# A change to a kernel

A Trainium2 kernel in raw Bass. Each change is traced through the code before it is run; then its result is given, and at the end why.

## The inputs

From the reference program:

~~~python
kernel_name = 'mk_gnn_preln_d4_gnn_r8_0139c0'
~~~

The reference program's inputs, by name, type and shape:

~~~text
x: float32 [12500, 64]
src: int32 [212500]
dst: int32 [212500]
edge_attr_16: float32 [212500, 16]
edge_attr_64: float32 [212500, 64]
L0_gnn_We_w: float32 [64, 64]
L0_gnn_We_b: float32 [64]
L0_gnn_eps: float32 [1, 1]
L0_gnn_W1: float32 [64, 128]
L0_gnn_b1: float32 [128]
L0_gnn_W2: float32 [128, 64]
L0_gnn_b2: float32 [64]
L1_gnn_W_m1: float32 [144, 64]
L1_gnn_b_m1: float32 [64]
L1_gnn_W_m2: float32 [64, 64]
L1_gnn_b_m2: float32 [64]
L1_gnn_W_u1: float32 [128, 64]
L1_gnn_b_u1: float32 [64]
L1_gnn_W_u2: float32 [64, 64]
L1_gnn_b_u2: float32 [64]
L1_gnn_gamma: float32 [64]
L1_gnn_beta: float32 [64]
L2_gnn_theta_w: float32 [64, 64]
L2_gnn_theta_b: float32 [64]
L2_gnn_phi_w: float32 [64, 64]
L2_gnn_phi_b: float32 [64]
L3_gnn_ws0: float32 [64, 128]
L3_gnn_wn0: float32 [64, 128]
L3_gnn_b0: float32 [128]
L3_gnn_ws1: float32 [128, 128]
L3_gnn_wn1: float32 [128, 128]
L3_gnn_b1: float32 [128]
L3_gnn_ws2: float32 [128, 64]
L3_gnn_wn2: float32 [128, 64]
L3_gnn_b2: float32 [64]
~~~

## The kernel

This version passes the check below. Parts that the changes do not touch are left out, as marked.

~~~python
import numpy as np
import concourse.bass as bass
from concourse import mybir
from contextlib import ExitStack
N = 12500
E = 212500
D = 64
H = 128
P = 128
LN_EPS = 1e-5
U = 16
HALF = U // 2
NT = -(-E // (P * U)) * U
# ... lines 14 to 21 left out
CHUNKS = -(-N // P)
ROWS = CHUNKS * P
COLS = ROWS + P
C7 = 7
NLOOP = CHUNKS // C7
NC = C7 * P
NF = C7 * D
# ... lines 29 to 45 left out
def gnn(nc, x_in, src_in, dst_in, next_in, dstrow_in, prevrow_in, ea_in, ef_in, pack_in, out):
    ctx = ExitStack()
    with ctx:
        def sb(name, shape, dt=F32):
            return ctx.enter_context(nc.sbuf_tensor(name, shape, dt))
        def sem(name):
            return ctx.enter_context(nc.semaphore(name))
        widths = [D, D, D, D, H, D]
        table = [nc.dram_tensor(f"table{k}", (ROWS, w), F32).ap() for k, w in enumerate(widths)]
        table_nm = [t.rearrange("(p c) f -> p (c f)", p=P) for t in table]
# ... lines 56 to 62 left out
        agg = sb("agg", [P, COLS])
        big = sb("big", [P, COLS])
        x_nm = sb("x_nm", [P, CHUNKS * D])
        h_nm = sb("h_nm", [P, CHUNKS * D])
# ... lines 67 to 80 left out
        AR = 7168
        arena = sb("arena", [P, AR])
        PS = ctx.enter_context(nc.psum_tensor("PS", [P, 8 * 512], F32))
# ... lines 84 to 93 left out
        def bank(b, n=512, o=0, rows=P):
            return PS[0:rows, b * 512 + o:b * 512 + o + n]
        def n3(ap):
            return ap.rearrange("p (c f) -> p c f", c=C7)
        msg_f, rest, S_f = arena[:, 0:U * H], arena[:, U * D:AR - U * P], arena[:, AR - U * P:AR]
        S = S_f.rearrange("p (t w) -> p t w", t=U)
        gathered = [sem(f"gathered{j}") for j in range(U)]
        phase = sem("phase")
        phases = dict(sp=0, act=0, pool=0, dve=0, pe=0)
# ... lines 103 to 109 left out
        for k in range(2):
            landed_before.append([n + FULL + (j < TAIL) for j, n in enumerate(landed_before[-1])])
# ... lines 112 to 120 left out
        PL0, PL1, PL2, PL3a, PL3b, PL3c = (Pass(k, n, r) for k, (n, r) in enumerate(
            [("l0", P), ("l1", D + 1), ("l2", D), ("l3a", D), ("l3b", H), ("l3c", D)]))
# ... lines 123 to 133 left out
        row_f = arena[:, U * H:AR - U * P]
        row_msg = row_f[:, 0:2 * H].rearrange("p (h f) -> p h f", h=2)
        row_S = row_f[:, 2 * H:2 * H + 2 * P].rearrange("p (h w) -> p h w", h=2)
        row_at = {who: row_f[0:1, 4 * P + k * P:5 * P + k * P].bitcast(I32).rearrange("p (h r) -> p h r", h=2)
                  for k, who in enumerate(("sp", "act"))}
        rows_of = {"sp": range(0, QROWS), "act": range(QROWS, P)}
        row_engine = {"sp": mybir.EngineType.SP, "act": mybir.EngineType.Activation}
        row_idx_in = {who: [sem(f"{who}_row_idx_in{h}") for h in range(2)] for who in ("sp", "act")}
# ... lines 142 to 220 left out
        def dve_add(dve, ps, b, i, js, first=0):
            for j in js:
                dve.wait_ge(ps.summed, i * U + j + 1 + U)
                dve.wait_ge(ps.added, i * U + j + 4)
                win = agg[0:ps.rows, bass.ds(b[first + j], P)]
                dve.tensor_tensor(out=win, in0=acc_slot(j, ps.rows), in1=win, op=ALU.add).then_inc(ps.added, 1)
# ... lines 227 to 259 left out
        win = big[:, 0:U * D].rearrange("p (t f) -> p t f", t=U)
        rel_all = big[:, U * D:U * D + HALF * P].bitcast(BF16).rearrange("p (h e) -> p h e", h=2)
        gap = big[:, 2 * U * P:2 * U * P + 4 * P]
        ST = big[:, 3 * U * P:3 * U * P + HALF * P].rearrange("p (t e) -> p t e", t=HALF)
        neg_col = w("index")
        relrow_f = h_nm[:, 2 * NT + NT // 2:3 * NT].bitcast(BF16)
        mask_f = h_nm[:, 2 * NT:2 * NT + NT // 2].bitcast(BF16)
# ... lines 267 to 270 left out
        class Stage:
            def __init__(self, name, on=None, turns=NLOOP, **steps):
                self.steps = {who: names.split() for who, names in steps.items()}
                on = on or {}
                self.sem = {who: on[who].sem[who] if who in on else sem(f"{name}_{who}") for who in steps}
                self.base = {who: on[who].end[who] if who in on else 0 for who in steps}
                self.end = {who: self.base[who] + (turns + 1) * len(names) for who, names in self.steps.items()}
                self.told = {who: 0 for who in steps}
            def start(self, eng, who):
                if who in self.sem:
                    eng.sem_inc(self.sem[who], len(self.steps[who]))
            def done(self, ins, who, name):
                names = self.steps[who]
                assert names[self.told[who] % len(names)] == name, (who, name)
                self.told[who] += 1
                ins.then_inc(self.sem[who], 1)
            def after(self, eng, i, *whos):
                for what in whos:
                    who, name = what.rstrip("<").split(".")
                    k = len(self.steps[who])
                    ahead = 0 if what.endswith("<") else k
                    eng.wait_ge(self.sem[who], i * k + self.base[who] + ahead + self.steps[who].index(name) + 1)
        def skewed(eng, who, stages, body, count=NLOOP):
            n = len(stages)
            for stage in stages:
                stage.start(eng, who)
            for k in range(n - 1):
                body(k, *(k - j >= 0 for j in range(n)))
            with eng.Fori(n - 1, count) as k:
                body(k, *[True] * n)
            for k in range(count, count + n - 1):
                body(k, *(k - j < count for j in range(n)))
            barrier(eng, who)
        NORM = "{0}sum {0}centred {0}sumsq {0}var {0}rstd {0}normed"
        AX0 = Stage("ax0", turns=NLOOP // 2, dve=NORM.format("") + " tab", act="squared std")
        AX1 = Stage("ax1", turns=NLOOP // 2, dve=NORM.format("") + " tab", act="squared std", sp="stored")
        AY = Stage("ay", turns=NLOOP // 2, pe="HT0 HT1", act="hT0 hT1")
        BX = Stage("bx", pe="Z O", act="zT", dve="bias x", pool="zero")
        BY = Stage("by", pe="HT TAB", act="squared std hT tab", dve=NORM.format(""), pool="h", sp="stored")
        C0 = Stage("c0", pe="H1T RU", act="hc hc2 agT h1T h1T2 rT rT2", pool="zero hb", on=dict(pe=AY, act=AX0))
        C1 = Stage("c1", pe="O", act="vsquared vstd", dve="v0 v " + NORM.format("v"), pool="scaled shifted x",
                   on=dict(act=AX1, dve=AX0))
        CY = Stage("cy", act="squared std", dve="sum centred sumsq var rstd normed2 normed", on=dict(act=AY, dve=AX1))
        CT = Stage("ct", pe="HT THPH", act="hT hT2 tab", dve="diff", sp="stored")
# ... lines 315 to 325 stand in the diff
        tb2_f = arena[:, AR - NC:AR]
        tb2 = tb2_f.rearrange("p (h c f) -> p h c f", h=2, c=C7)
        hc, xc, sq, hs, tb, vv = (n3(a) for a in (hc_f, xc_f, sq_f, hs_f, tb_f, v_f))
# ... lines 329 to 334 stand in the diff
        def ncol(i):
            return bass.ds(i * NC, NC)
        NA = C7 // 2 * P + P
        NB = NC - NA
        OA = NA // P * D
        (c_hc, c_uT, c_r, c_xc_f, c_sq_f, c_hs_f, c_hT, c_tb_f, c_v_f, c_vn_f, c_h1, c_xv_f, c_sv_f, c_hb_f, c_deg
         ) = carve(NF, NC, NA, NF, NF, NF, NA, NF, NF, NF, NA, NF, NF, NF, P)
        c_xc, c_sq, c_hs, c_tb, c_v, c_vn, c_xv, c_sv, c_hb = (
            n3(a) for a in (c_xc_f, c_sq_f, c_hs_f, c_tb_f, c_v_f, c_vn_f, c_xv_f, c_sv_f, c_hb_f))
# ... lines 344 to 346 left out
        def halves():
            return [(0, 512), (512, NC)]
# ... lines 349 to 352 left out
        def _(sp):
            sp.dma_start(W[:, :], pack_in).then_inc(s_load_x, 16)
            sp.dma_start(x_nm[:, :], x_in).then_inc(s_load_x, 16)
            sp.dma_start(src_idx[:, 0:NT], src_in).then_inc(s_load, 16)
            sp.dma_start(base[:, 0:NT], dst_in[0:1, :]).then_inc(s_load, 16)
            for k, a in enumerate((dst_in, next_in, dstrow_in, prevrow_in, dst_in[0:1, :].to_broadcast([P, NT]))):
                sp.dma_start(big[:, k * NT:(k + 1) * NT].bitcast(I32), a).then_inc(s_load, 16)
            barrier(sp, "sp")
            def store_loop(lp, what, src, dst, n, count=NLOOP):
                with sp.Fori(0, count) as i:
                    lp.after(sp, i, what)
# ... lines 364 to 370 stand in the diff
            barrier(sp, "sp")
            def attributes_in(i, h):
                sp.wait_ge(PL0.summed, i * U + (h + 1) * HALF)
                sp.dma_start(ea_f[:, h * HALF * D:(h + 1) * HALF * D],
                             ea_in[bass.ds((i * 2 + h) * P, P), :]).then_inc(ea_in_sem[h], 16)
                sp.dma_start(ef[0:16, h, :], ef_in[:, bass.ds((i * 2 + h) * HALF * P, HALF * P)]
                             ).then_inc(ef_in_sem[h], 16)
            def terms_out(i, h):
                sp.wait_ge(ew_sb, i * 2 + h + 3)
# ... lines 380 to 394 left out
            sp.dma_start(dst_dram[ROWS:ROWS + P, :], agg[:, ROWS:ROWS + D]).then_inc(s_mask, 16)
# ... lines 396 to 406 left out
            with sp.Fori(0, NLOOP) as i:
                BY.after(sp, i, "act.tab")
                sp.dma_start(table_nm[1][:, nf(i)], tb2_f[:, 0:NF]).then_inc(s_tab[BY], 16)
                sp.dma_start(dst_rows[:, bass.ds(i * C7, C7), :], n3(tb2_f[:, NF:2 * NF])).then_inc(s_tab[BY], 16)
                sp.wait_ge(s_tab[BY], i * 32 + 32)
                sp.sem_inc(BY.sem["sp"], 1)
# ... lines 413 to 439 left out
            sp.dma_start(deg_dram[0:1, :], agg[D:D + 1, 0:ROWS]).then_inc(s_load, 16)
            sp.wait_ge(s_load, 8 * 16)
            sp.dma_start(c_deg[0:CHUNKS, :], deg_dram[0, :].rearrange("(c p) -> c p", p=P)).then_inc(s_load, 16)
            store_loop(CT, "act.tab", c_tb_f, table_nm[2], NF)
# ... lines 444 to 457 left out
            store_loop(DY, "dve.normed", hs_f, table_nm[3], NF)
            barrier(sp, "sp")
            def idx_pass(ps):
                idx_in(sp, ps, 0, 0)
                idx_in(sp, ps, 0, 1)
                row_numbers_in(sp, "sp", 0, 0)
                row_numbers_in(sp, "sp", 1, 1)
                with sp.Fori(0, QUADS) as q:
                    for h in range(2):
                        row_turn(sp, ps, "sp", q, h,
                                 lambda c: next_idx_summed(sp, ps, q * 4 + h * 2 + c // 2, c % 2))
# ... lines 469 to 478 stand in the diff
                GX.after(sp, i, "dve.x")
                sp.dma_start(out[:, nf(i)], x_nm[:, nf(i)]).then_inc(out_stored, 16)
            sp.wait_ge(out_stored, 16 * NLOOP)
            barrier(sp, "sp")
        @block.gpsimd
        def _(pool):
            pool.memset(src_idx[:, NT:NT + U], 0).then_inc(s_zero, 1)
            pool.memset(base[:, NT:NT + HALF], 0).then_inc(s_zero, 1)
            pool.memset(rel[:, NT:NT + HALF], 0.0).then_inc(s_zero, 1)
            pool.memset(rel_end[:, NT:NT + HALF], 0.0).then_inc(s_zero, 1)
            pool.wait_ge(s_zero, 4)
            pool.memset(agg[D:P, :], 0.0).then_inc(s_zero, 1)
            pool.memset(agg[0:D, ROWS:COLS], 0.0).then_inc(s_zero, 1)
            pool.wait_ge(s_zero, 6)
            barrier(pool, "pool")
            def keep_h(stage, i):
                stage.after(pool, i, "pool.h<", "dve.normed")
                stage.done(pool.tensor_copy(h_nm[:, nf(i)], hs_f), "pool", "h")
            def zeros(stage, i, *consumers):
                stage.after(pool, i, *consumers)
                stage.done(pool.tensor_copy(agg[:, ncol(i)], w("zero").to_broadcast([P, NC])), "pool", "zero")
            barrier(pool, "pool")
            def loop_b(k, x, y):
                if x:
                    zeros(BX, k, "pe.Z")
                if y:
                    keep_h(BY, k - 1)
            def zero_loop(stage, *consumers):
                stage.start(pool, "pool")
                with pool.Fori(0, NLOOP) as i:
                    zeros(stage, i, *consumers)
                barrier(pool, "pool")
            pool_gathers(pool, PL0, PL0.used, 1)
            barrier(pool, "pool")
            skewed(pool, "pool", (BX, BY), loop_b)
            pool_gathers(pool, PL1, PL1.used, 4)
            barrier(pool, "pool")
            def on_pool(stage, i, name, ins):
                stage.done(ins, "pool", name)
                stage.after(pool, i, "pool." + name)
            def spread_row(name):
                return w(name).rearrange("p (c f) -> p c f", c=1).to_broadcast([P, C7, D])
            def loop_c(k, x, v, y, t):
                n = k - 1
                if x:
                    C0.after(pool, k, "act.agT")
                    C0.done(pool.tensor_copy(agg[0:D, ncol(k)], w("zero")[0:D].to_broadcast([D, NC])), "pool", "zero")
                if v:
                    C1.after(pool, n, "dve.vnormed")
                    on_pool(C1, n, "scaled", pool.tensor_tensor(c_vn, c_vn, spread_row("gamma"), ALU.mult))
                    on_pool(C1, n, "shifted", pool.tensor_tensor(c_vn, c_vn, spread_row("beta"), ALU.add))
                    on_pool(C1, n, "x", pool.tensor_tensor(x_nm[:, nf(n)], c_vn_f, x_nm[:, nf(n)], ALU.add))
                if x:
                    if v:
                        C1.after(pool, n, "dve.v")
                    C0.done(pool.tensor_tensor(c_hb, n3(h_nm[:, nf(k)]), spread_row("bu2"), ALU.add), "pool", "hb")
            skewed(pool, "pool", (C0, C1, CY, CT), loop_c)
            pool_gathers(pool, PL2, PL2.used, 1)
            barrier(pool, "pool")
# ... lines 538 to 547 stand in the diff
        @block.scalar
        def _(act):
            def copy(lp, i, name, dst, src, *waits, func=ACT.Copy, **kw):
                lp.after(act, i, *waits)
                lp.done(act.activation(dst, src, func, **kw), "act", name)
            def norm_parts(lp, i, pre=""):
                copy(lp, i, pre + "squared", sq_f, xc_f, f"dve.{pre}centred", func=ACT.Square)
                copy(lp, i, pre + "std", stat[:, 3], stat[:, 2], f"dve.{pre}var", func=ACT.Sqrt)
            barrier(act, "act")
            def loop_a(k, x, y):
                if x:
                    for h, lp in enumerate((AX0, AX1)):
                        copy(lp, k, "squared", a_sq[:, h], a_xc[:, h], "dve.centred", func=ACT.Square)
                    copy(AX0, k, "std", stat[:, 3], stat[:, 2], "dve.var", func=ACT.Sqrt)
                    copy(AX1, k, "std", stat1[:, 3], stat1[:, 2], "dve.var", func=ACT.Sqrt)
                if y:
                    for h in range(2):
                        copy(AY, k - 1, f"hT{h}", agg[0:D, ncol((k - 1) * 2 + h)], bank(2 * h, NC, rows=D),
                             f"pe.HT{h}", scale=one_eps[0:D, :])
            AX0.start(act, "act")
            skewed(act, "act", (AX1, AY), loop_a, NLOOP // 2)
# ... lines 569 to 577 left out
            def loop_b(k, x, y):
                m = k - 1
                if y:
                    copy(BY, m, "squared", sq_f, xc_f, "dve.centred", func=ACT.Square)
                    copy(BY, m, "std", stat[:, 3], stat[:, 2], "dve.var", func=ACT.Sqrt)
                if x:
                    copy(BX, k, "zT", zT, bank(2, NC), "pe.Z", "pe.O<", func=ACT.Relu, bias=w("b1"))
                if y:
                    copy(BY, m, "hT", hT[0:D], bank(5, NC, rows=D), "pe.HT", "pe.TAB<")
                    copy(BY, m, "tab", tb2.rearrange("p h c f -> p c h f"),
                         bank(0, NC).rearrange("p (c h f) -> p c h f", c=C7, h=2), "pe.TAB", "sp.stored<")
            skewed(act, "act", (BX, BY), loop_b)
            act.sem_inc(spread, 2)
            act.sem_inc(relued, 2)
            def spread_tiles(i, g):
# ... lines 593 to 599 left out
                act.activation(ST[:, g % 2 * 4:g % 2 * 4 + 4, :], gap.rearrange("p (t e) -> p t e", t=4), ACT.Relu,
                               bias=1.0, scale=-1.0).then_inc(spread, 1)
            def relu_sums(i, g):
                act.wait_ge(PL1.used, i * 4 + g + 5)
                act.wait_ge(PL1.summed, i * U + 4 * g + 4)
                act.activation(msg1[:, 4 * g:4 * g + 4, 0:D],
                               pre[:, g % 2, :].rearrange("p (t f) -> p t f", t=4), ACT.Relu).then_inc(relued, 1)
# ... lines 607 to 623 left out
            def split_copy(lp, i, name, dst, b, *waits, **kw):
                copy(lp, i, name, dst[:, 0:NB], bank(b, NB), *waits, **kw)
                if "bias" in kw:
                    kw = dict(kw, bias=kw["bias"][0:D])
                copy(lp, i, name + "2", dst[0:D, NB:NA], bank(b, NA - NB, NB, D), **kw)
            def loop_c(k, x, v, y, t):
                n, m, r = k - 1, k - 2, k - 3
                if x:
                    hk = n3(h_nm[:, nf(k)])
                    copy(C0, k, "hc", n3(c_hc)[:, 0::2, :], hk[:, 0:NA // P, :], "pe.H1T<")
                    copy(C0, k, "hc2", n3(c_hc)[:, 1::2, :], hk[:, NA // P:C7, :])
                    copy(C0, k, "agT", c_uT[0:D + 1], agg[0:D + 1, ncol(k)], "pe.RU<")
                if t:
                    split_copy(CT, r, "hT", c_hT, 3, "pe.HT", "pe.THPH<")
                if x:
                    split_copy(C0, k, "h1T", c_h1, 2, "pe.H1T", "pe.RU<")
                if v:
                    copy(C1, n, "vsquared", c_sv_f, c_xv_f, "dve.vcentred", func=ACT.Square)
                if y:
                    copy(CY, m, "squared", c_sq_f, c_xc_f, "dve.centred", func=ACT.Square)
                if x:
                    if v:
                        C1.after(act, n, "pe.O")
                    split_copy(C0, k, "rT", c_r, 4, "pe.RU", func=ACT.Relu, bias=w("bu1"))
                if v:
                    copy(C1, n, "vstd", stat1[:, 3], stat1[:, 2], "dve.vvar", func=ACT.Sqrt)
                if t:
                    copy(CT, r, "tab", c_tb, n3(bank(0, NC))[:, :, 0:D], "pe.THPH", "sp.stored<", "dve.diff<")
                if y:
                    copy(CY, m, "std", stat[:, 3], stat[:, 2], "dve.var", func=ACT.Sqrt)
            skewed(act, "act", (C0, C1, CY, CT), loop_c)
# ... lines 655 to 663 left out
            def loop_d(k, x, y, z):
                m = k - 1
                if x:
                    copy(DX, k, "aggc", aggc[0:D], agg[0:D, ncol(k)], "pe.T<", func=ACT.Identity, bias=w("thb"))
                if y:
                    copy(DY, m, "squared", sq_f, xc_f, "dve.centred", func=ACT.Square)
                if z:
                    DY.after(act, m - 1, "pe.SELF")
                    copy(DZ, m - 1, "self", big[:, ncol(m - 1)], bank(4, NC))
                if y:
                    copy(DY, m, "std", stat[:, 3], stat[:, 2], "dve.var", func=ACT.Sqrt)
                    copy(DY, m, "hT", hT[0:D], bank(2, NC, rows=D), "pe.HT", "pe.SELF<")
            def row_pass(ps):
                row_numbers_in(act, "act", 0, 0)
                row_numbers_in(act, "act", 1, 1)
                with act.Fori(0, QUADS) as q:
                    for h in range(2):
                        row_turn(act, ps, "act", q, h)
                row_numbers_done(act, ps, "act")
# ... lines 683 to 711 stand in the diff
                copy(GX, i, "aggc", aggc[0:D], agg[0:D, ncol(i)], "pe.T<")
            barrier(act, "act")
        @block.vector
        def _(dve):
            count = [0]
            def setup(ins):
                count[0] += 1
                ins.then_inc(s_setup, 1)
                dve.wait_ge(s_setup, count[0])
            def chain(lp, i, name, ins):
                lp.done(ins, "dve", name)
                lp.after(dve, i, "dve." + name)
            def norm_centre(lp, i, src, pre="", xc=xc, stat=stat):
                chain(lp, i, pre + "sum", dve.reduce_sum(stat[:, 0], src, AX.X))
                chain(lp, i, pre + "centred", dve.scalar_tensor_tensor(
                    out=xc, in0=stat[:, 0].to_broadcast([P, C7, D]), scalar=-1.0 / D, in1=src, op0=ALU.mult,
                    op1=ALU.add))
            def norm_var(lp, i, pre="", sq=sq, stat=stat):
                lp.after(dve, i, f"act.{pre}squared")
                chain(lp, i, pre + "sumsq", dve.reduce_sum(stat[:, 1], sq, AX.X))
                chain(lp, i, pre + "var", dve.tensor_scalar(stat[:, 2], stat[:, 1], 1.0 / D, LN_EPS, ALU.mult, ALU.add))
            def norm_scale(lp, i, dst, pre="", relu=True, xc=xc, stat=stat):
                rstd = stat[:, 1]
                lp.after(dve, i, f"act.{pre}std")
                chain(lp, i, pre + "rstd", dve.reciprocal(rstd, stat[:, 3]))
                if relu:
                    ins = dve.scalar_tensor_tensor(out=dst, in0=xc, scalar=0.0, in1=rstd.to_broadcast([P, C7, D]),
                                                   op0=ALU.max, op1=ALU.mult)
                else:
                    ins = dve.tensor_tensor(dst, xc, rstd.to_broadcast([P, C7, D]), ALU.mult)
                chain(lp, i, pre + "normed", ins)
            def bcast(name, n=D):
                return w(name).rearrange("p (c f) -> p c f", c=1).to_broadcast([P, C7, n])
            dve.wait_ge(s_load_x, 2 * 16)
            setup(dve.tensor_scalar(one_eps[:, :], w("eps"), 1.0, None, ALU.add))
            barrier(dve, "dve")
            AX0.start(dve, "dve")
            AX1.start(dve, "dve")
            with dve.Fori(0, NLOOP // 2) as k:
                two = [(h, lp, st, n3(x_nm[:, nf(k * 2 + h)])) for h, lp, st in ((0, AX0, stat), (1, AX1, stat1))]
# ... lines 752 to 758 left out
                for h, lp, _, _ in two:
                    AX1.after(dve, k, "sp.stored<")
                    chain(lp, k, "tab", dve.tensor_tensor(a_tb[:, h], a_hs[:, h], bcast("we_b"), ALU.add))
            dve.wait_ge(s_load, 7 * 16)
            dst, nxt, dstrow, prevrow, base_b = (big[:, k * NT:(k + 1) * NT].bitcast(I32) for k in range(5))
            f0, f1 = big[:, 5 * NT:6 * NT], big[:, 6 * NT:7 * NT]
            rel_f, m_f = h_nm[:, 0:NT], h_nm[:, NT:2 * NT]
            hi_i, lo_i = f0.bitcast(I32), f1.bitcast(I32)
            setup(dve.tensor_scalar(hi_i, src_idx[:, 0:NT], 7, None, ALU.logical_shift_right))
            setup(dve.tensor_scalar(lo_i, src_idx[:, 0:NT], P - 1, None, ALU.bitwise_and))
            setup(dve.scalar_tensor_tensor(out=src_idx[:, 0:NT], in0=lo_i, scalar=float(CHUNKS), in1=hi_i,
                                           op0=ALU.mult, op1=ALU.add))
# ... lines 771 to 783 left out
            def row_sums_pass(ps):
# ... lines 785 to 797 left out
                def row_add(q, h, done):
                    b = dve_bases(bass.ds(q * 2 + ROW_AT + h, 1))
                    dve.wait_ge(rows_summed[h], q + ps.turns + 2)
                    dve.wait_ge(ps.added, done + 4)
                    win = agg[0:ps.rows, bass.ds(b[0], P)]
                    dve.tensor_tensor(out=win, in0=bank(4 + h, P, 0, ps.rows), in1=win, op=ALU.add
# ... lines 804 to 807 left out
                def quad(q, first):
                    regular(q * 4, range(U))
                    if not first:
                        row_add(q - 1, 1, q * 4 * U + U)
                    regular(q * 4 + 1, range(U), None if first else row_is_in(q - 1, 1))
# ... lines 813 to 831 left out
            setup(dve.scalar_tensor_tensor(out=rel_f, in0=rel_f, scalar=1.0, in1=m_f, op0=ALU.add, op1=ALU.mult))
            setup(dve.tensor_scalar(rel_end[:, 0:NT], rel_f, -1.0, None, ALU.add))
            setup(dve.tensor_tensor(m_f, dstrow, prevrow, ALU.is_equal))
            setup(dve.tensor_scalar(m_f, m_f, -0.5, 3.3895313892515355e38, ALU.add, ALU.mult))
# ... lines 836 to 842 left out
            def loop_b(k, x, y):
                m = k - 1
                if y:
                    norm_centre(BY, m, n3(x_nm[:, nf(m)]))
                    norm_var(BY, m)
                    BY.after(dve, m, "pe.HT<", "pool.h<")
                    norm_scale(BY, m, hs)
                if x:
                    xk = x_nm[:, nf(k)]
                    chain(BX, k, "bias", dve.tensor_tensor(n3(xk), n3(xk), bcast("b2"), ALU.add))
                    BX.after(dve, k, "pe.O")
                    chain(BX, k, "x", dve.tensor_tensor(xk, bank(4, NF), xk, ALU.add))
            skewed(dve, "dve", (BX, BY), loop_b)
# ... lines 856 to 875 left out
            def edge_sums(i, g):
# ... lines 877 to 880 left out
                dve.tensor_tensor(pre[:, g % 2, :], bank(4 + g % 2, 4 * D),
                                  ewl[:, g // 2, (g % 2) * 4 * D:(g % 2 + 1) * 4 * D], ALU.add).then_inc(pre_ew, 1)
# ... lines 883 to 885 left out
                dve.tensor_tensor(pre[:, g % 2, :], pre[:, g % 2, :],
                                  msg_f[:, 4 * g * D:4 * (g + 1) * D], ALU.add).then_inc(PL1.used, 1)
# ... lines 888 to 891 left out
            def loop_c(k, x, v, y, t):
                n, m, r = k - 1, k - 2, k - 3
                vst, yst = stat1, stat
                if v:
                    C1.after(dve, n, "pe.O")
                    C0.after(dve, n, "pool.hb")
                    C1.done(dve.tensor_tensor(c_v_f[:, 0:OA], bank(6, OA), c_hb_f[:, 0:OA], ALU.add), "dve", "v0")
                    chain(C1, n, "v", dve.tensor_tensor(c_v_f[:, OA:NF], bank(5, NF - OA), c_hb_f[:, OA:NF], ALU.add))
                    norm_centre(C1, n, c_v, "v", xc=c_xv, stat=vst)
                if y:
                    C1.after(dve, m, "pool.x")
                    norm_centre(CY, m, n3(x_nm[:, nf(m)]), xc=c_xc, stat=yst)
                if v:
                    norm_var(C1, n, "v", sq=c_sv, stat=vst)
                if y:
                    CY.after(dve, m, "act.squared")
                    chain(CY, m, "sumsq", dve.reduce_sum(yst[:, 1], c_sq, AX.X))
                if v:
                    C1.after(dve, n, "pool.x<")
                    norm_scale(C1, n, c_vn, "v", relu=False, xc=c_xv, stat=vst)
                if y:
                    chain(CY, m, "var", dve.tensor_scalar(yst[:, 2], yst[:, 1], 1.0 / D, LN_EPS, ALU.mult, ALU.add))
                if t:
                    CT.after(dve, r, "act.tab")
                    chain(CT, r, "diff", dve.tensor_tensor(n3(h_nm[:, nf(r)]), n3(bank(0, NC))[:, :, D:2 * D],
                                                           c_tb, ALU.subtract))
                if y:
                    if t:
                        CT.after(dve, r, "pe.HT")
                    rstd = yst[:, 1]
                    CY.after(dve, m, "act.std")
                    chain(CY, m, "rstd", dve.reciprocal(rstd, yst[:, 3]))
                    for name, at, own in (("normed2", slice(1, C7, 2), slice(NA // P, C7)),
                                          ("normed", slice(0, C7, 2), slice(0, NA // P))):
                        CY.done(dve.scalar_tensor_tensor(
# ... lines 927 to 930 left out
            skewed(dve, "dve", (C0, C1, CY, CT), loop_c)
# ... lines 932 to 934 left out
            setup(dve.tensor_tensor(w("thb"), w("thb"), w("phb"), ALU.add))
# ... lines 936 to 953 left out
            def loop_d(k, x, y):
                m = k - 1
                if y:
                    norm_centre(DY, m, n3(x_nm[:, nf(m)]))
                if x:
                    chain(DX, k, "zero", dve.memset(kept, 0.0))
                if y:
                    norm_var(DY, m)
                    DY.after(dve, m, "pe.HT<", "sp.stored<")
                    norm_scale(DY, m, hs)
                if x:
                    xk = x_nm[:, nf(k)]
                    DX.after(dve, k, "pe.T")
                    chain(DX, k, "y", dve.tensor_tensor(v_f, bank(0, NF), h_nm[:, nf(k)], ALU.add))
                    chain(DX, k, "keep", dve.scalar_tensor_tensor(
                        out=hc, in0=vv, scalar=0.0, in1=no_in[:, bass.ds(k * C7, C7), :].to_broadcast([P, C7, D]),
                        op0=ALU.mult, op1=ALU.is_equal))
                    hold(dve)
# ... lines 972 to 1003 stand in the diff
                GX.after(dve, i, "pe.T")
                chain(GX, i, "mean", dve.tensor_tensor(
                    vv, n3(bank(0, NF)), rdeg[:, bass.ds(i * C7, C7), :].to_broadcast([P, C7, D]), ALU.mult))
                chain(GX, i, "sum", dve.tensor_tensor(v_f, v_f, h_nm[:, nf(i)], ALU.add))
                chain(GX, i, "x", dve.scalar_tensor_tensor(out=x_nm[:, nf(i)], in0=v_f, scalar=0.0, in1=x_nm[:, nf(i)],
                                                           op0=ALU.max, op1=ALU.add))
            barrier(dve, "dve")
        @block.tensor
        def _(pe):
            def mm(out_, lhsT, rhs, start=True, stop=True):
                return pe.matmul(out_, lhsT, rhs, start=start, stop=stop)
            def transposes(dst_bank, src3, rows_in, cols_in):
                hold(pe)
                for c in range(C7):
                    last = pe.transpose(bank(dst_bank, rows_in, c * rows_in, cols_in), src3(c),
                                        w("ident")[0:rows_in, 0:rows_in])
                return last
            barrier(pe, "pe")
            AY.start(pe, "pe")
            with pe.Fori(0, NLOOP // 2) as i:
                for h, lp in enumerate((AX0, AX1)):
                    lp.after(pe, i, "dve.normed")
                    AY.after(pe, i, f"act.hT{h}<")
                    AY.done(transposes(2 * h, lambda c, h=h: a_hs[:, h, c, :], P, D), "pe", f"HT{h}")
# ... lines 1028 to 1037 left out
            with pe.Fori(0, NIT) as i:
                for h in range(2):
                    pe.wait_ge(ef_in_sem[h], i * 16 + 16)
                    pe.wait_ge(ew_sb, i * 2 + h + 1)
                    for t in range(HALF):
                        last = mm(bank(4 + h, D, t * D), ef[0:17, h, t * P:(t + 1) * P], w("wc"))
                    last.then_inc(ew_mm, 1)
# ... lines 1045 to 1055 left out
            def loop_b(k, x, y):
                m = k - 1
                if x:
                    BX.after(pe, k, "act.zT<")
                    for a, b in halves():
                        last = mm(bank(2, b - a, a), wz[:, :], agg[:, bass.ds(k * NC + a, b - a)])
                    BX.done(last, "pe", "Z")
                if y:
                    BY.after(pe, m, "dve.normed", "act.hT<")
                    BY.done(transposes(5, lambda c: hs[:, c, :], P, D), "pe", "HT")
                if x:
                    BX.after(pe, k, "act.zT", "dve.x<")
                    for c in range(C7):
                        last = mm(bank(4, D, c * D), zT[:, chunk(c)], w("w2"))
                    BX.done(last, "pe", "O")
                if y:
                    BY.after(pe, m, "act.hT", "act.tab<")
                    hold(pe)
                    for c in range(C7):
                        last = mm(bank(0, P, c * P), hT[0:D, chunk(c)], w("wab"))
                    BY.done(last, "pe", "TAB")
            skewed(pe, "pe", (BX, BY), loop_b)
# ... lines 1078 to 1101 left out
            def pair_transposes(dst_bank, src):
                hold(pe)
                for c in range(C7 // 2):
                    pe.transpose(bank(dst_bank, P, c * P), src[:, c * 2 * D:(c + 1) * 2 * D], w("ident"))
                return pe.transpose(bank(dst_bank, P, NB, D), src[:, NF - D:NF], w("ident"))
            def loop_c(k, x, v, y, t):
                n, r = k - 1, k - 3
                if v:
                    C0.after(pe, n, "act.rT2")
                    C1.after(pe, n, "dve.v<")
                    hold(pe)
                    for c in in_pairs:
                        o, at = half_of(c)
                        last = mm(bank(5 if o else 6, D, at * D), c_r[o:o + D, chunk(at)], w("wu2")[o:o + D])
                    C1.done(last, "pe", "O")
                if t:
                    CY.after(pe, r, "dve.normed")
                    CT.after(pe, r, "act.hT2<")
                    CT.done(pair_transposes(3, c_hs_f), "pe", "HT")
                if x:
                    C0.after(pe, k, "act.hc2", "act.h1T2<")
                    C0.done(pair_transposes(2, c_hc), "pe", "H1T")
                    C0.after(pe, k, "act.agT", "act.rT2<")
                    for o, a, n_ in ((0, 0, NA), (D, NA, NB)):
                        mm(PS[o:o + D, 4 * 512:4 * 512 + n_], wcomb[:, :], c_uT[0:D + 1, a:a + n_], stop=False)
                    C0.after(pe, k, "act.h1T2")
                    hold(pe)
                    for o, n_ in ((0, NA), (D, NB)):
                        last = mm(PS[o:o + D, 4 * 512:4 * 512 + n_], w("wu1a")[o:o + D], c_h1[o:o + D, 0:n_],
                                  start=False)
                    C0.done(last, "pe", "RU")
                if t:
                    CT.after(pe, r, "act.hT2", "act.tab<", "dve.diff<")
                    hold(pe)
                    for c in in_pairs:
                        o, at = half_of(c)
                        last = mm(bank(0, H, c * H), c_hT[o:o + D, chunk(at)], w("thph")[o:o + D])
                    CT.done(last, "pe", "THPH")
            for stage in (C0, C1, CY, CT):
                stage.start(pe, "pe")
# ... lines 1142 to 1160 left out
            def back_and_sums(i, g):
# ... lines 1162 to 1164 left out
                for j in range(4):
                    last = pe.transpose(bank(4 + g % 2, D, j * D), run[:, g % 2, j * P:(j + 1) * P],
                                        w("ident")[0:D, 0:D])
                last.then_inc(back_t, 1)
# ... lines 1169 to 1181 left out
            def loop_d(k, x, y):
                m = k - 1
                if x:
                    DX.after(pe, k, "act.aggc", "dve.y<")
                    hold(pe)
                    for c in range(C7):
                        last = pe.transpose(bank(0, D, c * D), aggc[0:D, chunk(c)], w("ident")[0:D, 0:D])
                    DX.done(last, "pe", "T")
                if y:
                    DY.after(pe, m, "dve.normed", "act.hT<")
                    DY.done(transposes(2, lambda c: hs[:, c, :], P, D), "pe", "HT")
                    DY.after(pe, m, "act.hT")
                    DZ.after(pe, m, "act.self<")
                    for c in range(C7):
                        last = mm(bank(4, H, c * H), hT[0:D + 1, chunk(c)], w("ws0"))
                    DY.done(last, "pe", "SELF")
            skewed(pe, "pe", (DX, DY), loop_d)
            def sage_pass(ps):
# ... lines 1200 to 1207 left out
                def quad(q, first):
                    regular(q * 4, range(U))
                    if not first:
# ... lines 1211 to 1214 left out
                    regular(q * 4 + 3, range(U))
                pe.sem_inc(ps.summed, U)
                if ps is PL3a:
                    pe.sem_inc(rows_summed[0], 1)
                    pe.sem_inc(rows_summed[1], 1)
                quad(0, True)
                with pe.Fori(1, QUADS) as q:
                    quad(q, False)
                regular(FULL, range(TAIL))
# ... lines 1224 to 1261 stand in the diff
                GX.after(pe, i, "act.aggc", "dve.mean<")
                hold(pe)
                for c in range(C7):
                    last = pe.transpose(bank(0, D, c * D), aggc[0:D, chunk(c)], w("ident")[0:D, 0:D])
                GX.done(last, "pe", "T")
            barrier(pe, "pe")
def kernel(x, src, dst, edge_attr_16, edge_attr_64, L0_gnn_We_w, L0_gnn_We_b, L0_gnn_eps, L0_gnn_W1, L0_gnn_b1,
           L0_gnn_W2, L0_gnn_b2, L1_gnn_W_m1, L1_gnn_b_m1, L1_gnn_W_m2, L1_gnn_b_m2, L1_gnn_W_u1, L1_gnn_b_u1,
           L1_gnn_W_u2, L1_gnn_b_u2, L1_gnn_gamma, L1_gnn_beta, L2_gnn_theta_w, L2_gnn_theta_b, L2_gnn_phi_w,
# ... lines 1271 to 1292 left out
    parts = dict(
# ... lines 1294 to 1305 left out
        sb1=every(L3_gnn_b1, H), wn1=a(L3_gnn_wn1), wns2=np.concatenate([a(L3_gnn_wn2), a(L3_gnn_ws2)], axis=1),
        sb2=every(L3_gnn_b2, D), zero=np.zeros((P, 1), np.float32),
# ... lines 1308 to 1311 left out
    arrays = dict(x_nm_in=np.ascontiguousarray(x_p), src_in=tiles(src_p), dst_in=tiles(dst_p),
# ... lines 1313 to 1323 left out
~~~

## The check

Each version is built for the chip and then run in the instruction-level simulator with its race detector on. The run must end, and the outputs must be finite and agree with the reference within bounds. A version can fail by a data race, a semaphore race, a deadlock, NaN or inf, wrong values, a read of memory that it has not written, or a refusal by the build. The simulator fills memory that was never written with NaN and refuses most reads of bytes that still belong to an earlier tile. The race detector takes semaphore waits and drains, with what follows from them, as order. Queue order serves between TensorE's matmuls and transposes, except in the row-tile case below; on another engine it does not order a compute instruction's write after an earlier compute instruction's read, whatever the distance. It also counts as data races, when nothing orders them, two engines on one PSUM bank and 32-partition quadrant, reads included; two matmuls from different row tiles of one tiling mode into one bank and quadrant; and two Pool instructions in which different Q7 cores both read or both write the same 16 partitions, the cores being counted from each operand's start partition. A wait on an engine's compute instruction covers its earlier compute instructions. Most reads of SBUF or PSUM bytes last written under another tensor's name are refused, padding included.

## Change 1, to the kernel above

~~~diff
--- before.py
+++ after.py
@@ -315,11 +315,15 @@
         DX = Stage("dx", pe="T", act="aggc", dve="zero y keep kept x", pool="zero")
         DY = Stage("dy", pe="HT SELF", act="squared std hT", dve=NORM.format(""), sp="stored")
         DZ = Stage("dz", act="self")
-        EX = Stage("ex", pe="M", act="aggc", dve="mean sum", pool="zero")
-        EY = Stage("ey", pe="ZT SELF", act="z zT", dve="self", sp="stored")
-        FX = Stage("fx", pe="M", act="aggc", dve="mean sum", pool="zero")
-        FY = Stage("fy", pe="ZT BOTH", act="z zT")
-        FZ = Stage("fz", act="tab", dve="self", sp="stored")
+        E0 = Stage("e0", act="aggc", pool="zero", on=dict(act=C0, pool=C0))
+        E1 = Stage("e1", pe="M", dve="mean sum", on=dict(pe=C0, dve=C1))
+        E2 = Stage("e2", pe="ZT", act="z", sp="stored", on=dict(pe=C1, act=C1))
+        E3 = Stage("e3", pe="SELF", act="zT", dve="self", on=dict(pe=CT, act=CT, dve=CT))
+        F0 = Stage("f0", act="aggc", pool="zero", on=dict(act=E0, pool=E0))
+        F1 = Stage("f1", pe="M", dve="mean sum", on=dict(pe=E1, dve=E1))
+        F2 = Stage("f2", pe="ZT", act="z", on=dict(pe=E2, act=E2))
+        F3 = Stage("f3", pe="BOTH", act="zT", on=dict(pe=E3, act=E3))
+        F4 = Stage("f4", act="tab", dve="self", sp="stored", on=dict(dve=E3, sp=E2))
         GX = Stage("gx", pe="T", act="aggc", dve="mean sum x")
         (hc_f, uT, zT, xc_f, sq_f, hs_f, hT, tb_f, v_f, r1) = carve(
             NF, NC, NC, NF, NF, NF, NC, NF, NF, NC)
@@ -329,6 +333,7 @@
         a_xc, a_sq, a_hs, a_tb = (a.rearrange("p (h c f) -> p h c f", h=2, c=C7) for a in carve(*[2 * NF] * 4))
         a_tb_f = arena[:, 6 * NF:8 * NF]
         aggc, z_f, zr_f, zT3, kept = uT, r1, zT, hT, zT[:, 0:NF]
+        zs_f = tb2_f
         zr = zr_f.rearrange("p (c f) -> p c f", c=C7)
         def nf(i):
             return bass.ds(i * NF, NF)
@@ -364,7 +369,7 @@
                     sp.dma_start(dst[:, bass.ds(i * n, n)], src).then_inc(s_tab[lp], 16)
                     sp.wait_ge(s_tab[lp], i * 16 + 16)
                     sp.sem_inc(lp.sem["sp"], 1)
-            s_tab = {lp: sem(f"rows_stored{n}") for n, lp in enumerate((AX1, BY, CT, DY, EY, FZ))}
+            s_tab = {lp: sem(f"rows_stored{n}") for n, lp in enumerate((AX1, BY, CT, DY, E2, F4))}
             for lp in s_tab:
                 lp.start(sp, "sp")
             store_loop(AX1, "dve.tab", a_tb_f, table_nm[0], 2 * NF, NLOOP // 2)
@@ -469,10 +474,10 @@
                 row_numbers_done(sp, ps, "sp")
                 barrier(sp, "sp")
             idx_pass(PL3a)
-            store_loop(EY, "act.z", zr_f, table_nm[4], NC)
+            store_loop(E2, "act.z", zr_f, table_nm[4], NC)
             barrier(sp, "sp")
             idx_pass(PL3b)
-            store_loop(FZ, "act.tab", tb_f, table_nm[5], NF)
+            store_loop(F4, "act.tab", tb_f, table_nm[5], NF)
             barrier(sp, "sp")
             idx_pass(PL3c)
             with sp.Fori(0, NLOOP) as i:
@@ -538,10 +543,10 @@
             zero_loop(DX, "act.aggc")
             pool_gathers_rows(pool, PL3a)
             barrier(pool, "pool")
-            zero_loop(EX, "act.aggc")
+            zero_loop(E0, "act.aggc")
             pool_gathers_rows(pool, PL3b)
             barrier(pool, "pool")
-            zero_loop(FX, "act.aggc")
+            zero_loop(F0, "act.aggc")
             pool_gathers_rows(pool, PL3c)
             barrier(pool, "pool")
             barrier(pool, "pool")
@@ -683,29 +688,34 @@
                 barrier(act, "act")
             skewed(act, "act", (DX, DY, DZ), loop_d)
             row_pass(PL3a)
-            def loop_e(k, x, y):
-                m = k - 1
-                if x:
-                    copy(EX, k, "aggc", aggc[0:D], agg[0:D, ncol(k)], "pe.M<")
-                if y:
-                    EX.after(act, m, "dve.sum")
-                    copy(EY, m, "z", zr_f, z_f, "pe.ZT<", "sp.stored<", func=ACT.Relu)
-                    copy(EY, m, "zT", zT3, bank(2, NC), "pe.ZT", "pe.SELF<")
-            skewed(act, "act", (EX, EY), loop_e)
+            def loop_e(k, e0, e1, e2, e3):
+                if e2:
+                    E1.after(act, k - 2, "dve.sum")
+                    copy(E2, k - 2, "z", zr_f, zs_f, "pe.ZT<", "sp.stored<", func=ACT.Relu)
+                if e3:
+                    E2.after(act, k - 3, "pe.ZT")
+                    copy(E3, k - 3, "zT", zT3, bank(2, NC), "pe.SELF<")
+                if e0:
+                    if e1:
+                        E1.after(act, k - 1, "pe.M")
+                    copy(E0, k, "aggc", aggc[0:D], agg[0:D, ncol(k)])
+            skewed(act, "act", (E0, E1, E2, E3), loop_e)
             row_pass(PL3b)
-            def loop_f(k, x, y, z):
-                m = k - 1
-                if x:
-                    copy(FX, k, "aggc", aggc, agg[:, ncol(k)], "pe.M<")
-                if y:
-                    FX.after(act, m, "dve.sum")
-                    copy(FY, m, "z", zr_f, z_f, "pe.ZT<", func=ACT.Relu)
-                if z:
-                    FY.after(act, m - 1, "pe.BOTH")
-                    copy(FZ, m - 1, "tab", tb, n3(bank(4, NC))[:, :, 0:D], "sp.stored<")
-                if y:
-                    copy(FY, m, "zT", zT3, bank(2, NC), "pe.ZT", "pe.BOTH<")
-            skewed(act, "act", (FX, FY, FZ), loop_f)
+            def loop_f(k, f0, f1, f2, f3, f4):
+                if f2:
+                    F1.after(act, k - 2, "dve.sum")
+                    copy(F2, k - 2, "z", zr_f, zs_f, "pe.ZT<", func=ACT.Relu)
+                if f3:
+                    F2.after(act, k - 3, "pe.ZT")
+                    copy(F3, k - 3, "zT", zT3, bank(2, NC), "pe.BOTH<")
+                if f4:
+                    F3.after(act, k - 4, "pe.BOTH")
+                    copy(F4, k - 4, "tab", tb, n3(bank(4, NC))[:, :, 0:D], "sp.stored<")
+                if f0:
+                    if f1:
+                        F1.after(act, k - 1, "pe.M")
+                    copy(F0, k, "aggc", aggc, agg[:, ncol(k)])
+            skewed(act, "act", (F0, F1, F2, F3, F4), loop_f)
             row_pass(PL3c)
             GX.start(act, "act")
             with act.Fori(0, NLOOP) as i:
@@ -972,32 +982,32 @@
                     chain(DX, k, "kept", dve.copy_predicated(kept, hc_f.bitcast(I32), v_f))
                     chain(DX, k, "x", dve.tensor_tensor(xk, kept, xk, ALU.add))
             skewed(dve, "dve", (DX, DY), loop_d)
-            def mean_and_self(stage, other, k):
-                stage.after(dve, k, "pe.M")
-                other.after(dve, k, "act.z<")
-                chain(stage, k, "mean", dve.tensor_tensor(
+            def mean_and_self(first, nextone, k):
+                first.after(dve, k, "pe.M")
+                chain(first, k, "mean", dve.tensor_tensor(
                     z_f.rearrange("p (c f) -> p c f", c=C7), bank(0, NC).rearrange("p (c f) -> p c f", c=C7),
                     rdeg[:, bass.ds(k * C7, C7), :].to_broadcast([P, C7, H]), ALU.mult))
-                chain(stage, k, "sum", dve.tensor_tensor(z_f, z_f, big[:, ncol(k)], ALU.add))
-            def loop_e(k, x, y):
-                if x:
-                    mean_and_self(EX, EY, k)
-                if y:
-                    EY.after(dve, k - 1, "pe.SELF")
-                    chain(EY, k - 1, "self", dve.tensor_tensor(
-                        big[:, ncol(k - 1)].rearrange("p (c f) -> p c f", c=C7),
+                nextone.after(dve, k, "act.z<")
+                chain(first, k, "sum", dve.tensor_tensor(zs_f, z_f, big[:, ncol(k)], ALU.add))
+            def loop_e(k, e0, e1, e2, e3):
+                if e1:
+                    mean_and_self(E1, E2, k - 1)
+                if e3:
+                    E3.after(dve, k - 3, "pe.SELF")
+                    chain(E3, k - 3, "self", dve.tensor_tensor(
+                        big[:, ncol(k - 3)].rearrange("p (c f) -> p c f", c=C7),
                         bank(4, NC).rearrange("p (c f) -> p c f", c=C7), bcast("sb1", H), ALU.add))
-            def loop_f(k, x, y, z):
-                if x:
-                    mean_and_self(FX, FY, k)
-                if z:
-                    FZ.after(dve, k - 2, "act.tab")
-                    chain(FZ, k - 2, "self", dve.tensor_tensor(
-                        n3(h_nm[:, nf(k - 2)]), n3(bank(4, NC))[:, :, D:2 * D], bcast("sb2"), ALU.add))
+            def loop_f(k, f0, f1, f2, f3, f4):
+                if f4:
+                    F4.after(dve, k - 4, "act.tab")
+                    chain(F4, k - 4, "self", dve.tensor_tensor(
+                        n3(h_nm[:, nf(k - 4)]), n3(bank(4, NC))[:, :, D:2 * D], bcast("sb2"), ALU.add))
+                if f1:
+                    mean_and_self(F1, F2, k - 1)
             row_sums_pass(PL3a)
-            skewed(dve, "dve", (EX, EY), loop_e)
+            skewed(dve, "dve", (E0, E1, E2, E3), loop_e)
             row_sums_pass(PL3b)
-            skewed(dve, "dve", (FX, FY, FZ), loop_f)
+            skewed(dve, "dve", (F0, F1, F2, F3, F4), loop_f)
             row_sums_pass(PL3c)
             GX.start(dve, "dve")
             with dve.Fori(0, NLOOP) as i:
@@ -1224,38 +1234,42 @@
                 row_sum(QUADS - 1, 1)
                 barrier(pe, "pe")
             sage_pass(PL3a)
-            def loop_e(k, x, y):
-                m = k - 1
-                if x:
-                    EX.after(pe, k, "act.aggc", "dve.mean<")
+            def loop_e(k, e0, e1, e2, e3):
+                if e1:
+                    E0.after(pe, k - 1, "act.aggc")
+                    E1.after(pe, k - 1, "dve.mean<")
                     for c in range(C7):
                         last = mm(bank(0, H, c * H), aggc[0:D, chunk(c)], w("wn0"))
-                    EX.done(last, "pe", "M")
-                if y:
-                    EY.after(pe, m, "act.z", "act.zT<")
-                    EY.done(transposes(2, lambda c: zr[:, c, :], P, H), "pe", "ZT")
-                    EY.after(pe, m, "act.zT", "dve.self<")
+                    E1.done(last, "pe", "M")
+                if e2:
+                    E2.after(pe, k - 2, "act.z")
+                    E3.after(pe, k - 2, "act.zT<")
+                    E2.done(transposes(2, lambda c: zr[:, c, :], P, H), "pe", "ZT")
+                if e3:
+                    E3.after(pe, k - 3, "act.zT", "dve.self<")
                     for c in range(C7):
                         last = mm(bank(4, H, c * H), zT3[:, chunk(c)], w("ws1"))
-                    EY.done(last, "pe", "SELF")
-            skewed(pe, "pe", (EX, EY), loop_e)
+                    E3.done(last, "pe", "SELF")
+            skewed(pe, "pe", (E0, E1, E2, E3), loop_e)
             sage_pass(PL3b)
-            def loop_f(k, x, y):
-                m = k - 1
-                if x:
-                    FX.after(pe, k, "act.aggc", "dve.mean<")
+            def loop_f(k, f0, f1, f2, f3):
+                if f1:
+                    F0.after(pe, k - 1, "act.aggc")
+                    F1.after(pe, k - 1, "dve.mean<")
                     for c in range(C7):
                         last = mm(bank(0, H, c * H), aggc[:, chunk(c)], w("wn1"))
-                    FX.done(last, "pe", "M")
-                if y:
-                    FY.after(pe, m, "act.z", "act.zT<")
-                    FY.done(transposes(2, lambda c: zr[:, c, :], P, H), "pe", "ZT")
-                    FY.after(pe, m, "act.zT")
-                    FZ.after(pe, m, "act.tab<", "dve.self<")
+                    F1.done(last, "pe", "M")
+                if f2:
+                    F2.after(pe, k - 2, "act.z")
+                    F3.after(pe, k - 2, "act.zT<")
+                    F2.done(transposes(2, lambda c: zr[:, c, :], P, H), "pe", "ZT")
+                if f3:
+                    F3.after(pe, k - 3, "act.zT")
+                    F4.after(pe, k - 3, "act.tab<", "dve.self<")
                     for c in range(C7):
                         last = mm(bank(4, H, c * H), zT3[:, chunk(c)], w("wns2"))
-                    FY.done(last, "pe", "BOTH")
-            skewed(pe, "pe", (FX, FY), loop_f)
+                    F3.done(last, "pe", "BOTH")
+            skewed(pe, "pe", (F0, F1, F2, F3), loop_f)
             sage_pass(PL3c)
             GX.start(pe, "pe")
             with pe.Fori(0, NLOOP) as i:
~~~

### Trace

1. The diff, in order.
- Stage table: EX, EY, FX, FY, FZ become E0–E3 and F0–F4. Most of their semaphores are taken from earlier stages through `on`, including `F4 ... sp="stored", on=dict(dve=E3, sp=E2)`.
- `zs_f = tb2_f`: columns AR-NC to AR of `arena`.
- SP: `s_tab` lists E2 and F4; the two store loops are renamed.
- Pool: `zero_loop` is called on E0 and F0.
- ACT: loop_e and loop_f become four and five stages deep; `z` reads `zs_f` and writes `zr_f`.
- DVE: `mean` goes to `z_f`, `sum` to `zs_f`; `self` moves to k-3 or k-4.
- PE: M, ZT and SELF/BOTH sit at k-1, k-2, k-3; banks 0–1, 2–3, 4–5.

2. Numbers. CHUNKS = ceil(12500/128) = 98, so NLOOP = 14, NC = 896, NF = 448. A shared semaphore gets `base = on[who].end[who]`, and `end = base + (turns + 1) * len(names)`. The `+ 1` pays for one `start`, which adds `len(steps)`. So the numbering is right only if, at every wait of the earlier stage, the later stage's `start` has not yet run.

3. Is each engine's start placed after the earlier stage's use? For the stages that take over a semaphore, ACT, PE and DVE call `start` inside `skewed`, or for C on PE in `for stage in (C0, C1, CY, CT): stage.start(pe, "pe")`. E starts only when E's skewed call is reached, and F when F's is. The C and E calls have passes with barriers between them, and so have E and F. Pool starts E0 and F0 in `zero_loop`. For example E1 on DVE takes C1's semaphore: AX0 ends at 7*8 = 56, C1 adds 15*8 = 120 and ends at 176, and E1's start raises the count from 176 to 178. No two stages in use at once share a semaphore: ACT uses C0's, C1's and CT's, PE the same three, DVE C1's and CT's. These four engines close.

4. SP does it differently: `for lp in s_tab: lp.start(sp, "sp")` runs once, before the first store loop. s_tab now holds E2 and F4. `F4.sem["sp"]` is `E2.sem["sp"]`. E2.start adds 1 and F4.start adds 1, both at the kernel's start. Does that disturb E2's waits? E2 sp has base 0 and end 15. The wait `"sp.stored<"` of turn i is `i*1 + 0 + 0 + 0 + 1` = i + 1.

5. By hand in loop E. Value at entry: 2, where the numbering expects 1.
- z(0) waits for 1: met.
- z(1) waits for 2: met already, with no store finished.
- Store 0's `sp.sem_inc` takes the value to 3; z(2) waits for 3, so it needs only store 0.
- Middle, i = 7: the wait is 8, reached at 2 + 6 stores, so stores 0–5 are done and store 6 is not covered.
- Last, i = 13: the wait is 14, so stores 0–11; store 12 is not covered.
Each z is one store too early.

6. What does the store read? `store_loop(E2, "act.z", zr_f, table_nm[4], NC)` issues a DMA from `zr_f` after z(i), then `sp.wait_ge(s_tab[lp], i * 16 + 16)`, then the sem_inc. z(i+1) writes that same single buffer: `copy(E2, k - 2, "z", zr_f, zs_f, "pe.ZT<", "sp.stored<", func=ACT.Relu)`. Could another wait order store 0 before z(1)? z(1) also waits on `E1 dve.sum(1)` and `pe.ZT(0)`. sum(1) waits on `act.z<`, that is z(0). ZT(0) waits on z(0) and on `act.zT<`. PE, DVE and Pool wait on no SP step in this loop, and the next barrier of SP comes after the store loop. So ZT(0) finishing says only that PE has read zr_f. Nothing orders the DMA's read of zr_f against ACT's write of turn 1. The Trainium skill's page on DMA bandwidth and descriptors gives the completion semaphore as the ordering for a DMA; SP waits on it, but ACT's wait is met without what SP adds afterwards.

7. Does the same excess harm F? At F's entry the value is 2 + 14 = 16. tab(0) waits `base 15 + 0 + 1` = 16, and tab(i) waits 16 + i, which needs stores 0..i-1. F is exact. Both starts come from SP in program order and only SP increments this semaphore, so no two engines' increments compete; a semaphore race is not the description.

8. Can the loops deadlock before that? Body k of E: ACT does z(k-2), which needs sum(k-2) from DVE's body k-1; zT(k-3) needs ZT(k-3) from PE's body k-1; aggc(k) needs M(k-1) from PE's body k. M(k-1) needs aggc(k-1) and mean(k-2), both from body k-1. ZT(k-2) needs z(k-2), and `act.zT<` means zT(k-3), both already ahead of aggc(k) on ACT. DVE's mean(k-1) needs M(k-1), sum(k-1) needs z(k-2), self(k-3) needs SELF(k-3). All edges point to an earlier body or an earlier position; no cycle. In F, tab(k-4) needs BOTH(k-4) from body k-1, BOTH(k-3) needs tab(k-4) and self(k-4), and DVE places self(k-4) before mean(k-1). No cycle. PE's four-stage `skewed` against five elsewhere still runs each step 14 times and has one barrier.

9. `zs_f` overlap: carve takes 6*448 + 4*896 = 6272 if it starts at the arena's first column, and tb2_f starts at 7168 - 896 = 6272. The carve body is left out. Both are slices of `arena`, `sum` writes zs_f before `z` reads it, and sum(i) waits for z(i-1). mean(i) rewrites z_f after sum(i-1), on which `chain` waited. Closed as far as printed.

10. PSUM: M writes banks 0–1 after `dve.mean<`. ZT writes banks 2–3 after `act.zT<`, and zT reads them after `E2.after(act, k - 3, "pe.ZT")`. SELF writes 4–5 after `dve.self<`; BOTH after tab and self; DVE's read of bank 4 in F comes after `act.tab`. No unguarded bank. aggc(k) follows M(k-1), so its rewrite is ordered as well.

11. Weighing. Step 6 is the only fault found, and it needs no particular schedule: the order is missing for turns 1 to 13, so a detector that goes by waits reports ACT's write of zr_f against SP's DMA read. If it were not reported, DRAM rows of table 4 could get the next turn's values, which would be wrong values, but the race is met first. Forecast: a data race on `zr_f` in loop E.

Verdict before the run: it fails with a data race (chance of passing: 4 in 100).

### Result

The version failed with a data race.

~~~text
RaceCondition: Single-core race (core 0)
WRITE(arena) without proper synchronization with prior op READ(arena) that updates rows_stored4 to 16, but this WRITE only waited on rows_stored4 >= 0. The prior op is SDMA packets on HWDGE queue of SP (qSPDynamicHW) engines 0,1,2,3,4,5,6,7,8,9,10,11,12,13,14,15 (#7068 on engine 0).
Prior Instruction I-1778 :  SP DMACopy out=[dt.float32@table4_set:R[SP_tmp_1776][[12544, 128], [1, 896]], R64[SP_bcreg1_lo:SP_bcreg1_hi]] in=[dt.float32@arena_set+1344:[[7168, 128], [1, 896]], R64[SP_bcreg1_lo:SP_bcreg1_hi]] queue=qSPDynamicHW mode=Copy oob_is_err=True cce_op=AluOpType.bypass single_packet=False ant_dge_precooked=True  update:S[rows_stored4]+=16
Current Instruction I-6290 : ACT Activation wait:S[e2_sp]>=R[Activation_tmp_6287] out=[dt.float32@arena_set+1344:[[7168, 128], [1, 896]]] in=[dt.float32@arena_set+6272:[[7168, 128], [1, 896]], 0, 1, 0] func=ActivationFunctionType.Relu  update:S[ax1_act]++1
~~~

## Trying a fix

Steps 4 to 6 of the trace found this fault. The message's `e2_sp` is the semaphore that F4 takes through `sp=E2`, `rows_stored4` is E2's entry in `s_tab`, and offset 1344 of `arena`, 896 wide, is `zr_f`. A separate SP semaphore for F4 removes its early increment.

~~~diff
--- before.py
+++ after.py
@@ -324,5 +324,5 @@
         F2 = Stage("f2", pe="ZT", act="z", on=dict(pe=E2, act=E2))
         F3 = Stage("f3", pe="BOTH", act="zT", on=dict(pe=E3, act=E3))
-        F4 = Stage("f4", act="tab", dve="self", sp="stored", on=dict(dve=E3, sp=E2))
+        F4 = Stage("f4", act="tab", dve="self", sp="stored", on=dict(dve=E3))
         GX = Stage("gx", pe="T", act="aggc", dve="mean sum x")
         (hc_f, uT, zT, xc_f, sq_f, hs_f, hT, tb_f, v_f, r1) = carve(
~~~

With its own semaphore E2 enters at 1, so z(i) needs i completed stores and follows the DMA read of `zr_f`. F4 gets base 0 and one start, so tab(i) needs i stores too. The table then creates three new semaphores, against seventeen for EX to FZ, so the count is no concern. The other shared semaphores start after barriers. The remaining risk is a fault in loop E or F that this race hid, or one in left-out lines. Chance of passing: 90 in 100.

The patched version passed the check.

The run confirms that a separate SP count for F4 removes the race and that no other fault shows in loops E and F in the simulator; the patched version was not run on a chip. The patch cures the fault and adds no order beyond what `"sp.stored<"` was written to ask. It gives up one shared semaphore. Starting F4 on SP after `store_loop(E2, ...)` would be another place; no run tested it.

## Why change 1 failed

The rule comes from the code: a later stage's `start` on a shared semaphore must be ordered after the earlier stage's last wait on it, or after the increments that this wait counts, because the earlier stage's waits, beyond its own base, count only what the earlier stage adds. Before the change, EY and FZ had separate SP semaphores, so starting every stage of `s_tab` at the outset was harmless. A chip could be harmed too, since nothing else holds the write back until the store has read: rows of table 4 could get the next turn's values (not run).

The trace in hindsight. The forecast was right. Step 4 decided it, by seeing that both starts run on SP at the outset, and step 5 recounts correctly: the entry value is 2, z(2) is met at 2 + 1 store, z(7) at 2 + 6, z(13) at 2 + 12. Its closing sentence, "Each z is one store too early", holds from z(1) on; z(0) needs no store. Step 2's "only if" is too strict: a start that has already run does no harm either where it is ordered after the increments that the wait counts. Step 3's 56 + 120 = 176 for DVE holds. Step 7's 2 + 14 = 16 also holds for the failing version; the patched version gives F4 a separate count.

Step 9 leaned on the left-out body of `carve`. The message's offsets with a row of 7168 confirm the assumed layout for `zr_f` and `zs_f`. The passing run bears out steps 8 and 10 for the simulator, since loops E and F are otherwise unchanged there.

To carry over. When a stage takes over another's semaphore with a computed base, check for each engine that its start increment is ordered after the earlier stage's last wait, or after the increments that this wait counts. An engine that starts both sharing stages up front lets the earlier stage's waits be met too early.
